# A change to a kernel

A Trainium2 kernel in raw Bass for eight cores. Each change is traced through the code before it is run; then its result is given, and at the end why.

## The inputs

From the reference program:

~~~python
kernel_name = 'mk_macaron_d1_jaxref_1024_be56a3'
def setup_inputs(seed: int = 0):
    np.random.seed(seed)
    _w = jnp.asarray
    def _L0_attn_setup():
        import jax, jax.numpy as jnp
        import numpy as np
        EMBED_DIM = 1024
        key = jax.random.key(seed)
        ks = jax.random.split(key, 9)
        s = 1.0 / np.sqrt(EMBED_DIM)
        d = EMBED_DIM
        return {'x': jax.random.normal(ks[0], (4, 2048, d), dtype=jnp.float32), 'Wq': jax.random.normal(ks[1], (d, d), dtype=jnp.float32) * s, 'bq': jnp.zeros((d,), dtype=jnp.float32), 'Wk': jax.random.normal(ks[2], (d, d), dtype=jnp.float32) * s, 'bk': jnp.zeros((d,), dtype=jnp.float32), 'Wv': jax.random.normal(ks[3], (d, d), dtype=jnp.float32) * s, 'bv': jnp.zeros((d,), dtype=jnp.float32), 'Wo': jax.random.normal(ks[4], (d, d), dtype=jnp.float32) * s, 'bo': jnp.zeros((d,), dtype=jnp.float32)}
    _L0_attn_in = _L0_attn_setup()
    def _L0_ffn_setup():
        import jax, jax.numpy as jnp
        import numpy as np
        B, S, D_MODEL, D_HIDDEN = (4, 2048, 1024, 4096)
        def act_quant(x):
            scale = 127.0 / jnp.clip(jnp.max(jnp.abs(x), axis=-1, keepdims=True), 1e-05)
            return jnp.clip(jnp.round(x * scale), -128, 127) / scale
        def weight_quant(w):
            scale = 1.0 / jnp.clip(jnp.mean(jnp.abs(w)), 1e-05)
            return jnp.clip(jnp.round(w * scale), -1, 1) / scale
        def bit_linear(x, w):
            xq = x + jax.lax.stop_gradient(act_quant(x) - x)
            wq = w + jax.lax.stop_gradient(weight_quant(w) - w)
            return jnp.einsum('bsd,hd->bsh', xq, wq)
        def depthwise_conv1d(x_bcl, w, b):
            y = jax.lax.conv_general_dilated(x_bcl, w, window_strides=(1,), padding=[(1, 1)], dimension_numbers=('NCH', 'OIH', 'NCH'), feature_group_count=x_bcl.shape[1])
            return y + b[None, :, None]
        key = jax.random.key(seed)
        ks = jax.random.split(key, 5)
        lim1 = 1.0 / np.sqrt(D_MODEL)
        lim2 = 1.0 / np.sqrt(D_HIDDEN)
        limc = 1.0 / np.sqrt(3.0)
        return {'x': jax.random.normal(ks[0], (B, S, D_MODEL), dtype=jnp.float32), 'w1': jax.random.uniform(ks[1], (D_HIDDEN, D_MODEL), jnp.float32, -lim1, lim1), 'conv_w': jax.random.uniform(ks[2], (D_HIDDEN, 1, 3), jnp.float32, -limc, limc), 'conv_b': jax.random.uniform(ks[3], (D_HIDDEN,), jnp.float32, -limc, limc), 'w2': jax.random.uniform(ks[4], (D_MODEL, D_HIDDEN), jnp.float32, -lim2, lim2)}
    _L0_ffn_in = _L0_ffn_setup()
    _d = {
        "L0_attn_x": _L0_attn_in["x"],
        "L0_attn_Wq": _L0_attn_in["Wq"],
        "L0_attn_bq": _L0_attn_in["bq"],
        "L0_attn_Wk": _L0_attn_in["Wk"],
        "L0_attn_bk": _L0_attn_in["bk"],
        "L0_attn_Wv": _L0_attn_in["Wv"],
        "L0_attn_bv": _L0_attn_in["bv"],
        "L0_attn_Wo": _L0_attn_in["Wo"],
        "L0_attn_bo": _L0_attn_in["bo"],
        "L0_ffn_w1": _L0_ffn_in["w1"],
        "L0_ffn_conv_w": _L0_ffn_in["conv_w"],
        "L0_ffn_conv_b": _L0_ffn_in["conv_b"],
        "L0_ffn_w2": _L0_ffn_in["w2"],
    }
    _x0 = _d["L0_attn_x"]
    _d["L0_attn_x"] = jax.random.normal(jax.random.fold_in(jax.random.key(seed), 1), (16, 2048, 1024), dtype=_x0.dtype)
    del _x0
    return _d
~~~

## The kernel

This version passes the check below. Parts that the changes do not touch are left out, as marked.

~~~python
import math
import dataclasses
import numpy as np
import ml_dtypes
import concourse.bass as bass
import concourse.mybir as mybir
from concourse.bass_utils import run_bass_kernel_spmd
F32 = mybir.dt.float32
BF16 = mybir.dt.bfloat16
ALU = mybir.AluOpType
ACT = mybir.ActivationFunctionType
AX = mybir.AxisListType
M1 = 12582912.0
M2 = 6755399441055744.0
S, D, H, NSEQ, TG = 2048, 1024, 4096, 2, 512
NT = S * NSEQ
NDC, NHC, NKC, NKG = D // 128, H // 128, S // 128, S // 512
NG, GPS, TPG = NT // TG, S // TG, TG // 128
NE = 2 * (GPS - 1) * NSEQ
NM, NK2, NY, LAG = 3, 20, 36, 14
# ... lines 21 to 24 left out
        self.sem = nc.alloc_semaphore(name)
# ... lines 26 to 29 left out
    def after(self, *key):
        self.n += 1
        self.now[key] = self.n
        return self.sem, 1
    def after_dma(self, *key):
        self.n += 16
        self.now[key] = self.n
        return self.sem, 16
    def also(self, *key):
        self.now[key] = self.n
    def at(self, *key):
        return self.sem, 1 if self.known is None else self.known[key]
    def so_far(self):
        return self.sem, self.n
# ... lines 44 to 47 left out
    def wait_ge(self, sem, value):
        if value > self.seen.get(id(sem), 0):
            self.e.wait_ge(sem, value)
            self.seen[id(sem)] = value
# ... lines 52 to 57 left out
        self.top = 0
        self.uid = 0
    def take(self, name, cols, dtype):
        n = cols * (4 if dtype == F32 else 2)
        n = (n + 63) // 64 * 64
        assert self.top + n <= self.size, (name, self.top, n, self.size)
        self.uid += 1
        t = self.nc.alloc_sbuf_tensor_at(f'c{self.uid}_{name}', [128, cols], dtype,
                                         offset=self.addr + self.top)
        self.top += n
        return t.ap()
# ... lines 69 to 106 left out
def before_in_tmp(pair):
    return max((m for m in range(max(0, pair - 6), pair) if not on_vector(m) and m % 2 == pair % 2), default=None)
# ... lines 109 to 114 stand in the diff
ON_ACT = (3, 7, 11, 15)
SUM_W2 = {2: 7, 5: 0, 7: 1, 9: 2, 11: 3, 13: 4, 15: 5, 16: 6}
def build(known):
# ... lines 118 to 121 left out
    d_x = dram('x_in', [NT, D], F32, 'ExternalInput')
# ... lines 123 to 130 left out
    d_out = dram('out', [NT, D], F32, 'ExternalOutput')
    d_x1 = dram('x1d', [NT, D], F32)
    d_x2 = dram('x2d', [NT, D], F32)
# ... lines 134 to 137 left out
    pma = [nc.alloc_psum_tensor(f'pma{i}', [128, 1024], F32).ap() for i in range(2)]
    po = nc.alloc_psum_tensor('po', [128, 1024], F32).ap()
    pmx = nc.alloc_psum_tensor('pmx', [128, 512], F32).ap()
    pst = nc.alloc_psum_tensor('pst', [128, 512], F32).ap()
# ... lines 142 to 144 left out
    ptk = pst.bitcast(BF16)
    sb = Sbuf(nc)
    ident = sb.take('ident', 128, BF16)
    onesr = sb.take('onesr', 128, F32)
    onesc = sb.take('onesc', 1, F32)
    magic = sb.take('magic', 1, F32)
# ... lines 151 to 159 left out
        sb.top = floor
# ... lines 161 to 172 left out
    f_sq = sb.take('F_sq', D, F32)
    f_k1tm = f_sq.bitcast(BF16)[:, 0:D]
    f_xe = sb.take('F_xe', D, F32)
    f_abs = [f_xe[:, i * TG:(i + 1) * TG] for i in range(2)]
    k1e_at = sb.top
    f_k1e = sb.take('F_k1e', NDC * NE, BF16)
    f_g1e = sb.take('F_g1e', NE, F32)
    f_ln = sb.take('F_ln', 48, F32)
# ... lines 181 to 193 left out
        return place[:, n % 2 * 2048:(n % 2 + 1) * 2048]
    sb.top = ffn_end
# ... lines 196 to 207 stand in the diff
    a_m = [over(16 * i, 'a_m' + 'hl'[i], NDC * D, BF16) for i in range(2)]
    a_vo = [over(32 + 16 * i, 'a_vo' + 'hl'[i], NDC * D, BF16) for i in range(2)]
    p_acc = [over(4 * i, f'p_acc{i}', D, F32) for i in range(2)]
    r_P = [over(4 * i, 'r_P' + 'hl'[i], S, BF16) for i in range(2)]
    r_PT = [over(8 + 4 * i, 'r_PT' + 'hl'[i], S, BF16) for i in range(2)]
    r_x = [over(16 + 4 * i, f'r_x{i}', D, F32) for i in range(2)]
# ... lines 214 to 228 left out
    def signal(name):
        return Sig(nc, name, known)
    ld_const, ld_m2 = signal('ld_const'), signal('ld_m2')
    ld_w1 = [signal(f'ld_w1_{n}') for n in range(16)]
    ld_w2 = [signal(f'ld_w2_{n}') for n in range(8)]
    st_m1 = [signal(f'st_m1_{i}') for i in range(NM)]
    st_m2 = signal('st_m2')
    ld_m1 = [signal(f'ld_m1_{i}') for i in range(NM)]
    ld_x = [signal(f'ld_x{i}') for i in range(2)]
    ld_r, ld_e = signal('ld_r'), signal('ld_e')
    ld_b, ld_mv = signal('ld_b'), signal('ld_mv')
# ... lines 240 to 245 stand in the diff
    st_mv = signal('st_mv')
    st_q = [signal('st_q0'), signal('st_q1')]
    sum_done, wtr_done = signal('sum_done'), signal('wtr_done')
    mm1_done, mm2_done = signal('mm1_done'), signal('mm2_done')
    prod_done, at_tr = signal('prod_done'), signal('at_tr')
    v_done, q_done = signal('v_done'), signal('q_done')
# ... lines 252 to 280 stand in the diff
                if i < 6:
                    q.wait_ge(*act_done.at(run, 'sq', n, i - 2))
                else:
# ... lines 284 to 289 stand in the diff
            if c >= NM:
                q.wait_ge(*mm1_done.at(run, 2 * (c - NM) + 1))
# ... lines 292 to 309 stand in the diff
            if run == 0 and G == 0:
                weight_transfers(q, m1_pair)
            if p + 1 < NG:
# ... lines 313 to 320 left out
                if t == 15:
# ... lines 322 to 327 stand in the diff
            if G >= 0 and G % 2 and G // 2 + NM < NG * NHC // 2:
                m1_pair(G // 2 + NM)
# ... lines 330 to 333 left out
            if quad(G) and quad(G)[2] == 1:
                g, a, _ = quad(G)
                n = 4 * g + a
                if n:
                    q.wait_ge(*pool_done.at(run, 'out', n - 1))
                q.e.dma_start(out=f_xr, in_=src[n * 128:(n + 1) * 128, :]).then_inc(*ld_r.after_dma(run, n))
            if quad(G - 2) and quad(G - 2)[2] == 7:
                g, a, _ = quad(G - 2)
# ... lines 342 to 347 stand in the diff
        q.wait_ge(*st_out.at(run, n))
    def weight_transfers(q, m1_pair):
        def w2_piece(t):
            place = q_place[W2_PLACE[t]]
            q.e.dma_start(out=place, in_=d_w['w2'][t * 128:(t + 1) * 128, :]).then_inc(*ld_w2[t].after_dma('w2'))
# ... lines 353 to 393 left out
    def key_loads(q, s):
# ... lines 395 to 404 left out
        for hl in range(2):
            q.e.dma_start(out=a_vo[hl], in_=d_vo[hl]).then_inc(*ld_vo.after_dma(s))
        for i in range(2, 4):
            key_load(q, s, i)
        q.wait_ge(*pv_done.at(s - 1, NKC - 1))
        q.wait_ge(*st_x[(NKC - 1) % 2].at('a', s - 1, NKC - 1))
        q.wait_ge(*st_x[(NKC - 2) % 2].at('a', s - 1, NKC - 2))
        for hl in range(2):
# ... lines 413 to 419 stand in the diff
                q.wait_ge(*v_done.at(s, NKC - 1))
                q.wait_ge(*st_mv.at('m'))
            if i % 4 == 0:
                for n in (2, 3):
                    q.wait_ge(*st_q[n % 2].at(s, i + n))
            if i >= 2:
# ... lines 426 to 458 stand in the diff
                weight_matmuls(q)
            if 0 <= p < NG:
                g, j = p, t
                if j == 0:
                    q.wait_ge(*act_done.at(run, 'k1', g, 3))
                    q.wait_ge(*pool_done.at(run, 'edges', g))
# ... lines 465 to 467 left out
                for h in range(2):
                    for dc in range(NDC):
                        ins = q.e.matmul(pma[G % 2][:, 255 + 257 * h:512 + 257 * h],
# ... lines 471 to 474 left out
            if 1 <= p <= NG:
                if t == 2:
# ... lines 477 to 480 left out
                    for a in range(TPG):
                        ins = q.e.transpose(pst[:, a * 128:(a + 1) * 128], mx[:, a * 128:(a + 1) * 128], identf)
                    ins.then_inc(*ffn_tr.after(run, 'mx', p - 1))
                if t == 3:
                    q.wait_ge(*vec_done.at(run, 's2', p - 1))
# ... lines 486 to 494 stand in the diff
                        q.wait_ge(*act_done.at(run, 'g1e'))
                    q.wait_ge(*vec_done.at(run, 'g1', n))
                    for a in range(TPG):
                        ins = spread(pst[:, a * 128:(a + 1) * 128], f_ln[:, 36 + a:37 + a], 128)
                    ins.then_inc(*ffn_tr.after(run, 'g1', n))
                if t in (14, 16, 18, 20):
# ... lines 501 to 503 left out
                    for dc in range(NDC):
                        ins = q.e.transpose(ptk[:, dc * 128:(dc + 1) * 128], f_k1tm[:, dc * 128:(dc + 1) * 128], ident)
                    ins.then_inc(*ffn_tr.after(run, 'k1', n, i))
            if quad(G):
# ... lines 508 to 513 left out
                for j in range(4 * k, 4 * k + 4):
                    pair = g * NHC + a // 2 * 16 + j // 2
                    q.wait_ge(*(vec_done if on_vector(pair) else act_done).at(run, 'k2', pair))
                    for e in range(2):
                        lo = k2_at(g, j, a // 2) + a % 2 * 128
                        ins = q.e.matmul(po[:, e * 512:(e + 1) * 512].rearrange('p (c n) -> p c n', c=4),
                                         f_k2[:, lo:lo + 128], blocks(f_m2T, 4 * e * H + j * 128, H, 4, 128),
                                         start=j == 0, stop=j == NHC - 1)
                ins.then_inc(*mm2_done.after(run, G))
            if run == 0 and G in P_HIGH[0:NDC]:
# ... lines 524 to 529 stand in the diff
            q.e.matmul(po[:, 0:1], onesc.to_broadcast([128, 128]), q_acc, start=True, stop=True
                       ).then_inc(*sum_done.after(w))
            for n in range(16):
# ... lines 533 to 537 left out
                for c in range(16):
                    ins = q.e.transpose(q_ptr[n % 2][:, c * 128:(c + 1) * 128], q_mq[n % 2][:, c * 128:(c + 1) * 128],
# ... lines 540 to 599 left out
        for dc in range(NDC):
# ... lines 601 to 616 left out
    def key_matmuls(q, s):
# ... lines 618 to 631 left out
        def queries(n):
# ... lines 633 to 637 left out
            for dc in range(NDC):
                ins = three(q, psc[2 + n % 2], cols(a_m, dc * D + c * 128, 128),
# ... lines 640 to 643 left out
        for i in range(NKC):
# ... lines 645 to 647 left out
            if i >= 4:
                for n in range(2 * i - 8, 2 * i - 6):
# ... lines 650 to 656 stand in the diff
            elif g == 0:
                q.wait_ge(*vec_done.at('l V', s, NKC - 2))
            elif g >= 2:
                q.wait_ge(*vec_done.at('l Q', s, 4 * NDC - 4 + g))
            for dc in range(NDC):
                ins = three(q, psc[g], cols(r_q[i % 2], dc * 128, 128), cols(a_K, dc * S + g * 512, 512),
                            dc == 0, dc == NDC - 1)
            ins.then_inc(*sc_done.after(s, i, g))
# ... lines 665 to 670 stand in the diff
            else:
                q.wait_ge(*(vec_done if n % 2 else act_done).at('l T', s, NKC - 1, n))
            for c in range(8):
                lo = half * 1024 + c * 128
                ins = q.e.transpose(ptr[n % 2][:, c * 128:(c + 1) * 128], r_P[hl][:, lo:lo + 128], ident)
            ins.then_inc(*at_tr.after('r', s, n))
        def values(i):
            q.wait_ge(*act_done.at('r T', s, 4 * i + 2))
# ... lines 679 to 684 stand in the diff
            ins.then_inc(*pv_done.after(s, i))
        for i in range(NKC + 1):
            if i < NKC:
                q.wait_ge(*ld_q[i % 2].at(s, i))
            for g in range(NKG):
                if i < NKC:
                    scores(i, g)
                if i:
                    if g == 0:
                        transposes(i - 1, 0)
# ... lines 695 to 700 stand in the diff
                values(i - 1)
    def vector_program(q):
        v = q.e
        def own():
            q.wait_ge(*vec_done.so_far())
        q.wait_ge(*ld_const.at('all'))
# ... lines 707 to 712 left out
        v.tensor_scalar(kap, kap, M2, M2, ALU.add, ALU.subtract).then_inc(*vec_done.after())
        own()
# ... lines 715 to 727 stand in the diff
                       ).then_inc(*vec_done.after(w, 'red', n))
    def weight_vectors(q):
        v = q.e
        def scale(w, last):
            q.wait_ge(*act_done.at(w, 'red', last))
            q.wait_ge(*vec_done.so_far())
# ... lines 734 to 780 left out
    def ffn_vectors(q, run):
        v = q.e
        def ln(n):
# ... lines 784 to 795 stand in the diff
            v.tensor_tensor(col(24), col(16), col(20), ALU.mult).then_inc(*vec_done.after())
            q.wait_ge(*vec_done.so_far())
# ... lines 798 to 815 stand in the diff
            n = p + 1
            if run == 0 and p < 0 and t % 2 == 0 and t // 2 < 16 - len(ON_ACT):
                weight_sum(q, 'w1', next(summed))
# ... lines 819 to 850 left out
            if n < NG:
                if t in (1, 3, 7, 9):
                    i = (1, 3, 7, 9).index(t)
                    q.wait_ge(*act_done.at(run, 'sum', n, i))
                    v.tensor_scalar(f_ln[:, i:i + 1], f_ln[:, i:i + 1], -1.0 / D, None, ALU.mult
                                    ).then_inc(*vec_done.after(run, 'mean', n, i))
                if t in (2, 4, 8, 10):
                    i = (2, 4, 8, 10).index(t)
                    q.wait_ge(*act_done.at(run, 'sq', n, i))
                    v.reduce_max(f_ln[:, 8 + i:9 + i], f_sq, AX.X).then_inc(*vec_done.after(run, 'sqmax', n, i))
                if t == 10:
# ... lines 862 to 871 stand in the diff
            if 0 <= p < NG:
                y = y_tile(p, t)
                q.wait_ge(*act_done.at(run, 'tap', G))
                v.scalar_tensor_tensor(y, two(pma[G % 2][:, 256:768]), convc[1][:, t:t + 1], y, ALU.mult, ALU.add
# ... lines 876 to 879 left out
            if quantised(G) and on_vector(pair_of(G)):
# ... lines 881 to 883 left out
                v.tensor_tensor(y, y, s2, ALU.mult).then_inc(*vec_done.after(run, 'scaled', pair))
                q.wait_ge(*mm2_done.at(run, k2_free(pair)))
# ... lines 886 to 891 stand in the diff
                split_low(q, P_HIGH.index(G - 1))
            if run == 0 and G - 3 in P_HIGH[0:NDC]:
                m = P_HIGH.index(G - 3)
                n = 2 * m + 1
                q.wait_ge(*at_tr.at(n))
# ... lines 897 to 950 left out
        dc, h = divmod(n % (2 * NDC), 2)
# ... lines 952 to 969 left out
        v.scalar_tensor_tensor(x, x, 1.0, a_ub, ALU.mult, ALU.mult, accum_out=st[:, 6:7]
                               ).then_inc(*vec_done.after())
# ... lines 972 to 976 left out
    def key_vectors(q, s):
# ... lines 978 to 984 left out
        for i in range(NKC):
# ... lines 986 to 990 left out
            v.tensor_tensor(a_V[1][:, i * D:(i + 1) * D], v_bank(i), a_V[0][:, i * D:(i + 1) * D], ALU.subtract
                            ).then_inc(*vec_done.after('l V', s, i))
            if i >= 4:
                for n in range(2 * i - 8, 2 * i - 6):
# ... lines 995 to 1001 stand in the diff
            for g in range(NKG):
                q.wait_ge(*sc_done.at(s, i, g))
                v.reduce_max(st[:, g:g + 1], psc[g], AX.X).then_inc(*vec_done.after())
            q.wait_ge(*vec_done.so_far())
            v.reduce_max(st[:, 4:5], st[:, 0:4], AX.X).then_inc(*vec_done.after())
            q.wait_ge(*vec_done.so_far())
# ... lines 1008 to 1040 left out
        for i in range(NKC + 1):
# ... lines 1042 to 1046 left out
                split(i)
            if s + 1 < NSEQ and i >= NKC - 1:
# ... lines 1049 to 1054 stand in the diff
        a = q.e
        for n in range(16):
# ... lines 1057 to 1085 stand in the diff
            if run == 0 and p < 0 and t in (4, 11, 17, 23):
                weight_abs(q, 'w1', ON_ACT[(4, 11, 17, 23).index(t)])
# ... lines 1088 to 1104 left out
            if quantised(G - 1):
                g, h, m = quantised(G - 1)
                pair = g * NHC + h * 16 + m
                if not on_vector(pair):
# ... lines 1109 to 1111 left out
                    a.activation(f_k2[:, pair % NK2 * 512:(pair % NK2 + 1) * 512], f_tmp[pair % 2], ACT.Identity,
                                 bias=nmagic).then_inc(*act_done.after(run, 'k2', pair))
            if n < NG:
                if t in (0, 2, 6, 8):
# ... lines 1116 to 1122 stand in the diff
                    i = (1, 3, 7, 9).index(t)
                    q.wait_ge(*vec_done.at(run, 'mean', n, i))
                    a.activation(f_sq, f_x[i % 2], ACT.Square, bias=f_ln[:, i:i + 1], accum_out=f_ln[:, 4 + i:5 + i]
                                 ).then_inc(*act_done.after(run, 'sq', n, i))
# ... lines 1127 to 1132 stand in the diff
                        q.wait_ge(*vec_done.at(run, 'hs', NHC * (n - 1) - 1))
                    a.activation(f_g1bc[n % 2][:, 1:1 + TG], pst, ACT.Copy).then_inc(*act_done.after(run, 'g1bc', n))
                if t in (14, 16, 18, 20):
                    i = (t - 14) // 2
                    q.wait_ge(*ffn_tr.at(run, 'k1', n, i))
# ... lines 1138 to 1145 left out
            if quad(G) and quad(G)[2] == 7:
                g, i, _ = quad(G)
                m = 4 * g + i
                q.wait_ge(*mm2_done.at(run, G))
                if m:
                    q.wait_ge(*st_out.at(run, m - 1))
                else:
                    q.wait_ge(*pool_done.at(run, 'k1e'))
                for h in range(2):
                    a.activation(f_out[:, h * 512:(h + 1) * 512], po[:, h * 512:(h + 1) * 512], ACT.Copy,
                                 scale=f_f[g % 2][:, i:i + 1]).then_inc(*act_done.after(run, 'out', m))
# ... lines 1157 to 1162 stand in the diff
                m = P_HIGH.index(G - 3)
                n = 2 * m
                q.wait_ge(*at_tr.at(n))
                a.activation(blocks(p_w['o'][0], m * 128, D, NDC, 128), eight(ptr[0]), ACT.Copy
                             ).then_inc(*act_done.after('p T', n))
# ... lines 1168 to 1172 left out
        q.e.activation(q_junk, half_piece(w, n), ACT.Abs, accum_out=q_red[w][:, n:n + 1]
                       ).then_inc(*act_done.after(w, 'red', n))
# ... lines 1175 to 1191 left out
        hi, _ = split_to(m)
# ... lines 1193 to 1228 left out
        dc, h = divmod(n % (2 * NDC), 2)
        hi, _ = cols(a_m if n >= 2 * NDC else a_vo, dc * D + h * 512, 512)
# ... lines 1231 to 1238 left out
        a.activation(l_junk, x, ACT.Copy, accum_out=st[:, 0:1]).then_inc(*act_done.after('l sum', s, i))
        q.wait_ge(*vec_done.at('l mean', s, i))
        a.activation(l_junk, x, ACT.Square, bias=st[:, 1:2], accum_out=st[:, 2:3]
                     ).then_inc(*act_done.after('l sq', s, i))
# ... lines 1243 to 1252 left out
    def key_scalars(q, s):
# ... lines 1254 to 1271 left out
        for i in range(NKC):
# ... lines 1273 to 1277 left out
            a.activation(a_V[0][:, i * D:(i + 1) * D], v_bank(i), ACT.Copy).then_inc(*act_done.after('l V', s, i))
            if i >= 4:
                for n in range(2 * i - 8, 2 * i - 6):
# ... lines 1281 to 1287 stand in the diff
            q.wait_ge(*at_tr.at('r', s, n))
            if i:
                q.wait_ge(*pv_done.at(s, i - 1))
            lo = b % 2 * 1024
            a.activation(r_PT[b // 2][:, lo:lo + 1024], ptr[n % 2], ACT.Copy).then_inc(*act_done.after('r T', s, n))
        for i in range(NKC + 1):
            if i:
                transposed(i - 1, 0)
                transposed(i - 1, 2)
            if i < NKC:
                st = r_st[i % 2]
                q.wait_ge(*vec_done.at('bias', s, i))
                if i >= 2:
                    q.wait_ge(*vec_done.at('r lo', s, i - 2))
                else:
                    q.wait_ge(*st_mv.at('m'))
                for g in range(NKG):
                    a.activation(r_e[i % 2][:, g * 512:(g + 1) * 512], psc[g], ACT.Exp, bias=st[:, 6:7], scale=SC,
                                 accum_out=st[:, 8 + g:9 + g]).then_inc(*act_done.after('exp', s, i, g))
            if s + 1 < NSEQ and i >= NKC - 1:
# ... lines 1308 to 1336 stand in the diff
            if quantised(G) and not on_vector(pair_of(G)):
# ... lines 1338 to 1343 left out
                v.tensor_tensor(two(tmp), y, s2, ALU.mult).then_inc(*pool_done.after(run, 'scaled', pair))
# ... lines 1345 to 1350 stand in the diff
                    q.wait_ge(*ld_x[i % 2].at(run, n, 4 + i))
                    q.wait_ge(*vec_done.at(run, 'c9', n))
                    x = f_x[i % 2]
                    v.tensor_scalar(x, x, f_ln[:, i:i + 1], f_ln[:, 32 + i:33 + i], ALU.add, ALU.mult
                                    ).then_inc(*pool_done.after(run, 'xk', n, i))
                if t == 22:
# ... lines 1357 to 1361 left out
                    for side, c in ((0, 0), (1, W1 - 1)):
                        k, b = edge(n, side), f_k1[n % 2]
                        to, g1 = blocks(b, c, W1, NDC, 1), f_g1bc[n % 2][:, c:c + 1]
# ... lines 1365 to 1367 left out
                        else:
                            v.tensor_copy(to, blocks(f_k1e, k, NE, NDC, 1)).then_inc(*pool_done.after())
                            v.tensor_copy(g1, f_g1e[:, k:k + 1]).then_inc(*pool_done.after())
                    pool_done.also(run, 'edges', n)
            if quad(G - 1) and quad(G - 1)[2] == 7:
                g, i, _ = quad(G - 1)
                m = 4 * g + i
# ... lines 1375 to 1380 stand in the diff
        block.vector(lambda e: vector_program(Queue(e)))
        block.scalar(lambda e: scalar_program(Queue(e)))
        block.gpsimd(lambda e: pool_program(Queue(e)))
    return nc, {s.name: s.now for s in signals}
def build_core():
    _, known = build({})
# ... lines 1387 to 1426 left out
~~~

## The check

Each version is built for the chip and then run in the instruction-level simulator with its race detector on. The run must end, and the outputs must be finite and agree with the reference within bounds. A version can fail by a data race, a semaphore race, a deadlock, NaN or inf, wrong values, a read of memory that it has not written, or a refusal by the build. The simulator fills memory that was never written with NaN and refuses most reads of bytes that still belong to an earlier tile. The race detector takes semaphore waits and drains, with what follows from them, as order. Queue order serves between TensorE's matmuls and transposes, except in the row-tile case below; on another engine it does not order a compute instruction's write after an earlier compute instruction's read, whatever the distance. It also counts as data races, when nothing orders them, two engines on one PSUM bank and 32-partition quadrant, reads included; two matmuls from different row tiles of one tiling mode into one bank and quadrant; and two Pool instructions in which different Q7 cores both read or both write the same 16 partitions, the cores being counted from each operand's start partition. A wait on an engine's compute instruction covers its earlier compute instructions. Most reads of SBUF or PSUM bytes last written under another tensor's name are refused, padding included.

## Change 1, to the kernel above

~~~diff
--- before.py
+++ after.py
@@ -109,6 +109,9 @@
 DRAIN = NHC * NG
 P_LOAD = [DRAIN + 1] * 2 + [DRAIN + 7 + 4 * m for m in range(6)] + [DRAIN + 36, DRAIN + 37] + [DRAIN + 38] * 2 + [None] * 20
 P_HIGH = [DRAIN + 5 + 4 * m for m in range(8)] + [DRAIN + 38 + m for m in range(4)]
+SP_STEPS = {5: 3, 7: 2, 9: 3, 11: 2, 15: 1}
+ROW_STEPS = {4: 3, 6: 2, 8: 3, 10: 2, 12: 1, 14: 1, 16: 9}
+PE_STEPS = {4: 1, 6: 2, 8: 2, 10: 2, 12: 2}
 KEY_AT = 24
 W1_PLACE = (4, 5, 1, 6, 2, 7, 3, 0)
 W2_PLACE = (4, 5, 1, 6, 2, 7, 3, 8)
@@ -196,12 +199,14 @@
     a_c = sb.take('a_c', NDC, F32)
     a_s0 = sb.take('a_s0', 1, F32)
     a_r = sb.take('a_r', NKC, F32)
+    r_st = [sb.take(f'r_st{i}', 16, F32) for i in range(2)]
+    f_le = sb.take('F_le', 48, F32)
+    sb.top -= 192
     p_b = {w: sb.take(f'p_b{w}', NDC, F32) for w in 'qkv'}
     p_bs = [sb.take(f'p_bs{hl}', NDC, BF16) for hl in 'hl']
     p_bb = sb.take('p_bb', NDC + 1, F32)
     sb.top = k1e_at
     l_st = [sb.take(f'l_st{i}', 8, F32) for i in range(2)]
-    r_st = [sb.take(f'r_st{i}', 16, F32) for i in range(2)]
     def over(kb, name, n, dtype):
         sb.top = floor + kb * 1024
         return sb.take(name, n, dtype)
@@ -240,6 +245,7 @@
     ld_p = [signal(f'ld_p{i}') for i in range(4)]
     ld_q = [signal('ld_q0'), signal('ld_q1')]
     ld_l = [signal('ld_l0'), signal('ld_l1')]
+    ld_rx = [signal('ld_rx0'), signal('ld_rx1')]
     ld_vo = signal('ld_vo')
     st_x = [signal(f'st_x{i}') for i in range(2)]
     st_out = signal('st_out')
@@ -252,29 +258,25 @@
     sc_done, pv_done = signal('sc_done'), signal('pv_done')
     ffn_tr = signal('ffn_tr')
     vec_done, act_done, pool_done = signal('vec_done'), signal('act_done'), signal('pool_done')
-    bar = signal('bar')
-    signals = [ld_const, *ld_w1, *ld_w2, *st_m1, st_m2, ld_m2, *ld_m1, *ld_x, ld_r, ld_e, ld_b, ld_mv, *ld_p, *ld_q, *ld_l, ld_vo, *st_x, st_out, st_mv, *st_q,
+    signals = [ld_const, *ld_w1, *ld_w2, *st_m1, st_m2, ld_m2, *ld_m1, *ld_x, ld_r, ld_e, ld_b, ld_mv, *ld_p, *ld_q, *ld_l, *ld_rx, ld_vo, *st_x, st_out, st_mv, *st_q,
                sum_done, wtr_done, mm1_done, mm2_done, prod_done, at_tr, v_done, q_done, sc_done, pv_done, ffn_tr,
-               vec_done, act_done, pool_done, bar]
-    loads = [ld_const, *ld_w2, *st_m1, st_m2, ld_m2, *ld_m1, *ld_x, ld_r, ld_e, ld_b, ld_mv, *ld_p, *ld_q, *ld_l, ld_vo, st_out]
-    stores = [*ld_w1, *st_x, st_mv, *st_q]
-    def barrier(q, who, k):
-        for s in loads if who == 'y' else stores if who == 's' else ():
-            if s.n:
-                q.wait_ge(*s.so_far())
-        q.e.drain().then_inc(*bar.after(who, k))
-        q.e.wait_ge(bar.sem, 5 * k)
+               vec_done, act_done, pool_done]
+    def steps(head, n):
+        for _ in range(n):
+            next(head)
     def sync_program(q):
         q.e.dma_start(out=ident, in_=d_ident).then_inc(*ld_const.after_dma('ident'))
         for i in range(3):
             q.e.dma_start(out=convc[i], in_=d_cw[i]).then_inc(*ld_const.after_dma('cw', i))
         q.e.dma_start(out=convb, in_=d_cb).then_inc(*ld_const.after_dma('all'))
-        ffn_loads(q, 0, d_x, d_x1)
+        for _ in ffn_loads(q, 0, d_x, d_x1):
+            pass
+        head = ffn_loads(q, 1, d_x2, d_out)
         for s in range(NSEQ):
             key_loads(q, s)
-            row_loads(q, s)
-        barrier(q, 'y', 1)
-        ffn_loads(q, 1, d_x2, d_out)
+            row_loads(q, s, head)
+        for _ in head:
+            pass
     def ffn_loads(q, run, src, dst):
         def x_tile(n, i):
             if i >= 2:
@@ -284,6 +286,8 @@
                     q.wait_ge(*vec_done.at(run, 'k1', n, i - 6))
             elif n:
                 q.wait_ge(*vec_done.at(run, 'k1', n - 1, i + 2))
+            elif run:
+                q.wait_ge(*vec_done.at('l r', NSEQ - 1, NKC - 2 + i))
             r = n * TG + i % 4 * 128
             q.e.dma_start(out=f_x[i % 2], in_=src[r:r + 128, :]).then_inc(*ld_x[i % 2].after_dma(run, n, i))
         def m1_pair(c):
@@ -292,18 +296,18 @@
             j = 2 * c % NHC
             q.e.dma_start(out=f_m1T[c % NM], in_=d_mT['w1'][:, j * D:(j + 2) * D]
                           ).then_inc(*ld_m1[c % NM].after_dma(run, c))
-        for s in range(NSEQ):
-            for b in range(1, GPS):
-                e, r = 2 * (s * (GPS - 1) + b - 1), s * S + b * TG - 1
-                q.e.dma_start(out=f_xe[e:e + 2, :], in_=src[r:r + 2, :]).then_inc(*ld_e.after_dma(run))
         x_tile(0, 0)
         x_tile(0, 1)
-        if run:
-            for c in range(NM):
-                m1_pair(c)
         for G in range(-NHC, LAST):
             p, t = divmod(G, NHC)
-            if run and G == -NHC + 20:
+            if run and G == -NHC + 12:
+                q.wait_ge(*sc_done.at(NSEQ - 1, NKC - 1, NKG - 1))
+                for c in range(NM):
+                    m1_pair(c)
+            if run and G == 0:
+                q.wait_ge(*pv_done.at(NSEQ - 1, NKC - 1))
+                for i in range(2):
+                    q.wait_ge(*st_x[i].at('a', NSEQ - 1, NKC - 2 + i))
                 for i in range(4):
                     q.e.dma_start(out=f_m2T[:, i * 8 * D:(i + 1) * 8 * D],
                                   in_=d_mT['w2'][:, i * 8 * D:(i + 1) * 8 * D]).then_inc(*ld_m2.after_dma(run))
@@ -322,6 +326,14 @@
                     x_tile(p + 1, 6)
                 if t == 17:
                     x_tile(p + 1, 7)
+            if G == -NHC + 10:
+                if run:
+                    q.wait_ge(*st_x[0].at('a', NSEQ - 1, 12))
+                    q.wait_ge(*st_q[0].at(NSEQ - 1, 14))
+                for s in range(NSEQ):
+                    for b in range(1, GPS):
+                        e, r = 2 * (s * (GPS - 1) + b - 1), s * S + b * TG - 1
+                        q.e.dma_start(out=f_xe[e:e + 2, :], in_=src[r:r + 2, :]).then_inc(*ld_e.after_dma(run))
             if t == 24 and p + 2 < NG:
                 x_tile(p + 2, 0)
                 x_tile(p + 2, 1)
@@ -342,6 +354,8 @@
                 n = 4 * g + a
                 q.wait_ge(*pool_done.at(run, 'out', n))
                 q.e.dma_start(out=dst[n * 128:(n + 1) * 128, :], in_=f_out).then_inc(*st_out.after_dma(run, n))
+            if G < 0:
+                yield
         n = 4 * NG - 1
         q.wait_ge(*pool_done.at(run, 'out', n))
         q.e.dma_start(out=dst[n * 128:(n + 1) * 128, :], in_=f_out).then_inc(*st_out.after_dma(run, n))
@@ -413,7 +427,7 @@
             q.e.dma_start(out=a_m[hl], in_=d_m[hl]).then_inc(*ld_mv.after_dma(s))
         for i in range(4, NKC):
             key_load(q, s, i)
-    def row_loads(q, s):
+    def row_loads(q, s, head):
         for i in range(NKC):
             t = s * NKC + i
             if i == 0:
@@ -426,33 +440,30 @@
                 q.wait_ge(*sc_done.at(s, i - 2, NKG - 1))
             for hl in range(2):
                 q.e.dma_start(out=r_q[i % 2][hl], in_=d_q[hl][t]).then_inc(*ld_q[i % 2].after_dma(s, i))
+            if s == NSEQ - 1 and i in SP_STEPS:
+                steps(head, SP_STEPS[i])
             if i >= 2:
                 q.wait_ge(*st_x[i % 2].at('a', s, i - 2))
             elif i == 0:
                 q.wait_ge(*q_done.at(s, 4 * NDC - 1))
-            q.e.dma_start(out=r_x[i % 2], in_=d_x1[t * 128:(t + 1) * 128, :]).then_inc(*ld_x[i % 2].after_dma('r', s, i))
+            q.e.dma_start(out=r_x[i % 2], in_=d_x1[t * 128:(t + 1) * 128, :]).then_inc(*ld_rx[i % 2].after_dma('r', s, i))
             if s == 0 and i == 2:
                 for n in range(2):
                     key_load(q, 1, n)
     def tensor_program(q):
         q.wait_ge(*ld_const.at('all'))
-        ffn_matmuls(q, 0)
+        for _ in ffn_matmuls(q, 0):
+            pass
+        head = ffn_matmuls(q, 1)
         product_matmuls(q)
         for s in range(NSEQ):
             key_matmuls(q, s)
-            row_matmuls(q, s)
-        barrier(q, 't', 1)
-        ffn_matmuls(q, 1)
+            row_matmuls(q, s, head)
+        for _ in head:
+            pass
     def ffn_matmuls(q, run):
         def spread(dst, col, n):
             return q.e.matmul(dst, col.to_broadcast([n, 128]), identf[0:n, 0:n], start=True, stop=True)
-        q.wait_ge(*pool_done.at(run, 'k1e'))
-        for dc in range(NDC):
-            ins = q.e.transpose(ptk[:, dc * NE:(dc + 1) * NE], f_k1tm[0:NE, dc * 128:(dc + 1) * 128],
-                                ident[0:NE, 0:NE])
-        ins.then_inc(*ffn_tr.after(run, 'k1e'))
-        q.wait_ge(*act_done.at(run, 'k1e'))
-        spread(pst[:, 0:NE], f_ln[0:NE, 47:48], NE).then_inc(*ffn_tr.after(run, 'g1e'))
         for G in range(-NHC, LAST):
             p, t = divmod(G, NHC)
             if run == 0 and G == 0:
@@ -486,9 +497,21 @@
                     for a in range(TPG):
                         ins = spread(pst[:, a * 128:(a + 1) * 128], f_s2[:, 12 + a:13 + a], 128)
                     ins.then_inc(*ffn_tr.after(run, 's2', p - 1))
+            if G == -NHC + 11:
+                if run:
+                    q.wait_ge(*vec_done.at('r T', NSEQ - 1, 4 * NKC - 5))
+                q.wait_ge(*pool_done.at(run, 'k1e'))
+                for dc in range(NDC):
+                    ins = q.e.transpose(ptk[:, dc * NE:(dc + 1) * NE], f_k1tm[0:NE, dc * 128:(dc + 1) * 128],
+                                        ident[0:NE, 0:NE])
+                ins.then_inc(*ffn_tr.after(run, 'k1e'))
+                q.wait_ge(*act_done.at(run, 'k1e'))
+                spread(pst[:, 0:NE], f_le[0:NE, 47:48], NE).then_inc(*ffn_tr.after(run, 'g1e'))
             n = p + 1
             if n < NG:
                 if t == 12:
+                    if run and n == 0:
+                        q.wait_ge(*vec_done.at('r T', NSEQ - 1, 4 * NKC - 1))
                     if n >= 2:
                         q.wait_ge(*act_done.at(run, 's2bc', n - 2))
                     else:
@@ -524,6 +547,8 @@
                 product_transposes(q, P_HIGH.index(G))
             if run == 0 and G == DRAIN + 41:
                 output_bias(q)
+            if G < 0:
+                yield
     def weight_matmuls(q):
         for w in ('w1', 'w2'):
             q.wait_ge(*vec_done.at(w, 'sum'))
@@ -650,7 +675,7 @@
                     queries(n)
         for n in range(2 * NKC - 8, 2 * NKC):
             queries(n)
-    def row_matmuls(q, s):
+    def row_matmuls(q, s, head):
         def scores(i, g):
             if i:
                 q.wait_ge(*act_done.at('exp', s, i - 1, g))
@@ -665,6 +690,8 @@
         def transposes(i, b):
             hl, half = divmod(b, 2)
             n = 4 * i + b
+            if (s, i, b) == (NSEQ - 1, NKC - 1, 1):
+                q.wait_ge(*act_done.at(1, 'g1e'))
             q.wait_ge(*vec_done.at('r lo' if hl else 'r hi', s, i))
             if n >= 2:
                 q.wait_ge(*(vec_done if n % 2 else act_done).at('r T', s, n - 2))
@@ -679,6 +706,8 @@
             q.wait_ge(*vec_done.at('r T', s, 4 * i + 3))
             q.wait_ge(*(vec_done.at('x2', s, i - 1) if i else vec_done.at('l V', s, NKC - 1)))
             for kc in range(NKC):
+                if (s, i) == (NSEQ - 1, NKC - 1) and kc in PE_STEPS:
+                    steps(head, PE_STEPS[kc])
                 for h in range(2):
                     ins = three(q, po[:, h * 512:(h + 1) * 512], cols(r_PT, kc * 128, 128),
                                 cols(a_V, kc * D + h * 512, 512), kc == 0, kc == NKC - 1)
@@ -695,6 +724,8 @@
                         transposes(i - 1, 1)
                     elif g < 3:
                         transposes(i - 1, g + 1)
+            if (s, i) == (NSEQ - 1, NKC - 1):
+                steps(head, 12)
             if i == NKC and s + 1 < NSEQ:
                 key_transposes(q, s + 1, 0)
             if i:
@@ -715,13 +746,15 @@
         v.tensor_scalar(magic, kap, (M2 - M1) / 2.0, M1, ALU.mult, ALU.add).then_inc(*vec_done.after())
         own()
         v.tensor_scalar(nmagic, magic, -1.0, None, ALU.mult).then_inc(*vec_done.after())
-        ffn_vectors(q, 0)
+        for _ in ffn_vectors(q, 0):
+            pass
+        head = ffn_vectors(q, 1)
         product_vectors(q)
         for s in range(NSEQ):
             key_vectors(q, s)
-            row_vectors(q, s)
-        barrier(q, 'v', 1)
-        ffn_vectors(q, 1)
+            row_vectors(q, s, head)
+        for _ in head:
+            pass
     def weight_sum(q, w, n):
         q.wait_ge(*(ld_w1[n].at('w1') if w == 'w1' else ld_w2[n // 2].at('w2')))
         q.e.reduce_sum(q_red[w][:, n:n + 1], half_piece(w, n), AX.X, apply_absolute_value=True
@@ -784,12 +817,12 @@
             return f_ln[:, n:n + 4]
         def ln_scales(rows, c, *key):
             def col(n):
-                return f_ln[0:rows, n:n + c]
+                return (f_le if key[0] == 'e' else f_ln)[0:rows, n:n + c]
             q.wait_ge(*vec_done.so_far())
             v.tensor_scalar(col(4), col(4), 1.0 / D, 1e-5, ALU.mult, ALU.add).then_inc(*vec_done.after(run, 'var', *key))
         def ln_rest(rows, c, *key):
             def col(n):
-                return f_ln[0:rows, n:n + c]
+                return (f_le if key[0] == 'e' else f_ln)[0:rows, n:n + c]
             q.wait_ge(*act_done.at(run, 'sd', *key))
             v.reciprocal(col(20), col(12)).then_inc(*vec_done.after())
             q.wait_ge(*vec_done.so_far())
@@ -798,18 +831,11 @@
             v.tensor_scalar(col(24), col(24), 1e-5, None, ALU.max).then_inc(*vec_done.after())
             q.wait_ge(*vec_done.so_far())
             v.reciprocal(col(28), col(24)).then_inc(*vec_done.after())
-            g1 = f_ln[0:rows, 47:48] if key[0] == 'e' else col(36)
+            g1 = f_le[0:rows, 47:48] if key[0] == 'e' else col(36)
             v.tensor_scalar(g1, col(24), 1.0 / 127.0, None, ALU.mult).then_inc(*vec_done.after(run, 'g1', *key))
             q.wait_ge(*vec_done.so_far())
             v.scalar_tensor_tensor(col(32), col(28), 127.0, col(20), ALU.mult, ALU.mult
                                    ).then_inc(*vec_done.after(run, 'c9', *key))
-        e = slice(0, NE)
-        q.wait_ge(*act_done.at(run, 'sum', 'e'))
-        v.tensor_scalar(f_ln[e, 0:1], f_ln[e, 0:1], -1.0 / D, None, ALU.mult).then_inc(*vec_done.after(run, 'mean', 'e'))
-        q.wait_ge(*act_done.at(run, 'sq', 'e'))
-        v.reduce_max(f_ln[e, 8:9], f_sq[e, :], AX.X).then_inc(*vec_done.after())
-        ln_scales(NE, 1, 'e')
-        ln_rest(NE, 1, 'e')
         summed = iter([n for n in range(16) if n not in ON_ACT])
         for G in range(-NHC, LAST):
             p, t = divmod(G, NHC)
@@ -862,10 +888,21 @@
                     ln_scales(128, 4, n)
                 if t == 11:
                     ln_rest(128, 4, n)
+                if G == -NHC + 11:
+                    e = slice(0, NE)
+                    q.wait_ge(*act_done.at(run, 'sum', 'e'))
+                    v.tensor_scalar(f_le[e, 0:1], f_le[e, 0:1], -1.0 / D, None, ALU.mult
+                                    ).then_inc(*vec_done.after(run, 'mean', 'e'))
+                    q.wait_ge(*act_done.at(run, 'sq', 'e'))
+                    v.reduce_max(f_le[e, 8:9], f_sq[e, :], AX.X).then_inc(*vec_done.after())
+                    ln_scales(NE, 1, 'e')
+                    ln_rest(NE, 1, 'e')
                 if t in (13, 15, 17, 19):
                     i = (t - 13) // 2
                     if i:
                         q.wait_ge(*ffn_tr.at(run, 'k1', n, i - 1))
+                    elif n == 0:
+                        q.wait_ge(*ffn_tr.at(run, 'k1e'))
                     q.wait_ge(*pool_done.at(run, 'xk', n, i))
                     v.tensor_scalar(f_k1tm, f_x[i % 2], magic, magic, ALU.add, ALU.subtract
                                     ).then_inc(*vec_done.after(run, 'k1', n, i))
@@ -886,6 +923,8 @@
                 q.wait_ge(*vec_done.at(run, 'scaled', pair))
                 v.tensor_scalar(two(f_k2[:, pair % NK2 * 512:(pair % NK2 + 1) * 512]), y, magic, magic, ALU.add,
                                 ALU.subtract).then_inc(*vec_done.after(run, 'k2', pair))
+            if G < 0:
+                yield
             if run == 0 and G == DRAIN + 4:
                 bias_vectors(q)
             if run == 0 and G - 1 in P_HIGH:
@@ -995,7 +1034,7 @@
                     query(n)
         for n in range(2 * NKC - 8, 2 * NKC):
             query(n)
-    def row_vectors(q, s):
+    def row_vectors(q, s, head):
         v = q.e
         def softmax(i):
             st = r_st[i % 2]
@@ -1049,6 +1088,8 @@
                 if i == NKC:
                     key_copy(q, s + 1, 0)
                 key_norm(q, s + 1, i - NKC + 1)
+            if s == NSEQ - 1 and i in ROW_STEPS:
+                steps(head, ROW_STEPS[i])
             if i:
                 out(i - 1)
     def scalar_program(q):
@@ -1057,29 +1098,33 @@
             a.dma_start(out=half_piece('w1', n).rearrange('p (t d) -> p t d', t=2),
                         in_=d_w['w1'][n * 256:(n + 1) * 256, :].rearrange('(t p) d -> p t d', p=128)
                         ).then_inc(*ld_w1[n].after_dma('w1'))
-        ffn_scalars(q, 0)
+        for _ in ffn_scalars(q, 0):
+            pass
+        head = ffn_scalars(q, 1)
         product_scalars(q)
         for s in range(NSEQ):
             key_scalars(q, s)
-            row_scalars(q, s)
-        barrier(q, 's', 1)
-        ffn_scalars(q, 1)
+            row_scalars(q, s, head)
+        for _ in head:
+            pass
     def ffn_scalars(q, run):
         a = q.e
-        e = slice(0, NE)
-        q.wait_ge(*ld_e.at(run))
-        a.activation(f_sq[e, :], f_xe[e, :], ACT.Copy, accum_out=f_ln[e, 0:1]).then_inc(*act_done.after(run, 'sum', 'e'))
-        q.wait_ge(*vec_done.at(run, 'mean', 'e'))
-        a.activation(f_sq[e, :], f_xe[e, :], ACT.Square, bias=f_ln[e, 0:1], accum_out=f_ln[e, 4:5]
-                     ).then_inc(*act_done.after(run, 'sq', 'e'))
-        q.wait_ge(*vec_done.at(run, 'var', 'e'))
-        a.activation(f_ln[e, 12:20].rearrange('p (c n) -> p c n', c=2)[:, :, 0:1],
-                     f_ln[e, 4:12].rearrange('p (c n) -> p c n', c=2)[:, :, 0:1], ACT.Sqrt
-                     ).then_inc(*act_done.after(run, 'sd', 'e'))
-        q.wait_ge(*ffn_tr.at(run, 'k1e'))
-        a.activation(f_k1e, ptk[:, 0:NDC * NE], ACT.Copy).then_inc(*act_done.after(run, 'k1e'))
-        q.wait_ge(*ffn_tr.at(run, 'g1e'))
-        a.activation(f_g1e, pst[:, 0:NE], ACT.Copy).then_inc(*act_done.after(run, 'g1e'))
+        def edges():
+            e = slice(0, NE)
+            q.wait_ge(*ld_e.at(run))
+            q.wait_ge(*vec_done.at(run, 'sqmax', 0, 3))
+            a.activation(f_sq[e, :], f_xe[e, :], ACT.Copy, accum_out=f_le[e, 0:1]).then_inc(*act_done.after(run, 'sum', 'e'))
+            q.wait_ge(*vec_done.at(run, 'mean', 'e'))
+            a.activation(f_sq[e, :], f_xe[e, :], ACT.Square, bias=f_le[e, 0:1], accum_out=f_le[e, 4:5]
+                         ).then_inc(*act_done.after(run, 'sq', 'e'))
+            q.wait_ge(*vec_done.at(run, 'var', 'e'))
+            a.activation(f_le[e, 12:20].rearrange('p (c n) -> p c n', c=2)[:, :, 0:1],
+                         f_le[e, 4:12].rearrange('p (c n) -> p c n', c=2)[:, :, 0:1], ACT.Sqrt
+                         ).then_inc(*act_done.after(run, 'sd', 'e'))
+            q.wait_ge(*ffn_tr.at(run, 'k1e'))
+            a.activation(f_k1e, ptk[:, 0:NDC * NE], ACT.Copy).then_inc(*act_done.after(run, 'k1e'))
+            q.wait_ge(*ffn_tr.at(run, 'g1e'))
+            a.activation(f_g1e, pst[:, 0:NE], ACT.Copy).then_inc(*act_done.after(run, 'g1e'))
         for G in range(-NHC, LAST):
             p, t = divmod(G, NHC)
             n = p + 1
@@ -1116,7 +1161,8 @@
                     i = (0, 2, 6, 8).index(t)
                     q.wait_ge(*ld_x[i % 2].at(run, n, i))
                     q.wait_ge(*vec_done.at(run, 'sqmax', n, i - 1) if i else
-                              ffn_tr.at(run, 'k1', n - 1, 3) if n else pool_done.at(run, 'k1e'))
+                              ffn_tr.at(run, 'k1', n - 1, 3) if n else at_tr.at('l', NSEQ - 1, NKC - 1, 1) if run else
+                              ld_x[0].at(run, n, 0))
                     a.activation(f_sq, f_x[i % 2], ACT.Copy, accum_out=f_ln[:, i:i + 1]
                                  ).then_inc(*act_done.after(run, 'sum', n, i))
                 if t in (1, 3, 7, 9):
@@ -1127,6 +1173,8 @@
                 if t == 10:
                     q.wait_ge(*vec_done.at(run, 'var', n))
                     a.activation(f_ln[:, 12:20], f_ln[:, 4:12], ACT.Sqrt).then_inc(*act_done.after(run, 'sd', n))
+                if G == -NHC + 11:
+                    edges()
                 if t == 12:
                     q.wait_ge(*ffn_tr.at(run, 'g1', n))
                     if n >= 2:
@@ -1157,6 +1205,8 @@
             if 0 <= p < NG:
                 q.wait_ge(*vec_done.at(run, 'y', G))
                 a.activation(y_tile(p, t), y_tile(p, t), ACT.Silu).then_inc(*act_done.after(run, 'silu', G))
+            if G < 0:
+                yield
             if run == 0 and G in P_HIGH:
                 split_high(q, P_HIGH.index(G))
             if run == 0 and G - 3 in P_HIGH[0:NDC]:
@@ -1281,7 +1331,7 @@
                     query(n)
         for n in range(2 * NKC - 8, 2 * NKC):
             query(n)
-    def row_scalars(q, s):
+    def row_scalars(q, s, head):
         a = q.e
         def transposed(i, b):
             n = 4 * i + b
@@ -1308,29 +1358,28 @@
                 if i == NKC:
                     key_copy_scalars(q, s + 1, 0)
                 key_norm_scalars(q, s + 1, i - NKC + 1)
+            if s == NSEQ - 1 and i in ROW_STEPS:
+                steps(head, ROW_STEPS[i])
             if i:
                 t = s * NKC + i - 1
                 q.wait_ge(*vec_done.at('x2', s, i - 1))
                 a.dma_start(out=d_x2[t * 128:(t + 1) * 128, :], in_=r_x[(i - 1) % 2]
                             ).then_inc(*st_x[(i - 1) % 2].after_dma('a', s, i - 1))
     def pool_program(q):
-        ffn_pool(q, 0)
+        for _ in ffn_pool(q, 0):
+            pass
+        head = ffn_pool(q, 1)
         q.wait_ge(*act_done.at('p ob'))
         for s in range(NSEQ):
             for i in range(NKC):
-                q.wait_ge(*ld_x[i % 2].at('r', s, i))
+                q.wait_ge(*ld_rx[i % 2].at('r', s, i))
                 q.e.tensor_tensor(r_x[i % 2], r_x[i % 2], a_ob, ALU.add).then_inc(*pool_done.after('xb', s, i))
-        barrier(q, 'p', 1)
-        ffn_pool(q, 1)
+                if (s, i) == (NSEQ - 1, NKC - 2):
+                    steps(head, 12)
+        for _ in head:
+            pass
     def ffn_pool(q, run):
         v = q.e
-        e = slice(0, NE)
-        q.wait_ge(*vec_done.at(run, 'c9', 'e'))
-        v.tensor_scalar(f_xe[e, :], f_xe[e, :], f_ln[e, 0:1], f_ln[e, 32:33], ALU.add, ALU.mult
-                        ).then_inc(*pool_done.after())
-        q.wait_ge(*pool_done.so_far())
-        v.tensor_scalar(f_k1tm[e, :], f_xe[e, :], magic[e, :], magic[e, :], ALU.add, ALU.subtract
-                        ).then_inc(*pool_done.after(run, 'k1e'))
         for G in range(-NHC, LAST):
             p, t = divmod(G, NHC)
             n = p + 1
@@ -1345,6 +1394,14 @@
                 q.wait_ge(*pool_done.at(run, 'scaled', pair))
                 v.tensor_scalar(tmp, tmp, magic, onesc, ALU.add, ALU.mult
                                 ).then_inc(*pool_done.after(run, 'k2', pair))
+            if G == -NHC + 11:
+                e = slice(0, NE)
+                q.wait_ge(*vec_done.at(run, 'c9', 'e'))
+                v.tensor_scalar(f_xe[e, :], f_xe[e, :], f_le[e, 0:1], f_le[e, 32:33], ALU.add, ALU.mult
+                                ).then_inc(*pool_done.after())
+                q.wait_ge(*pool_done.so_far())
+                v.tensor_scalar(f_k1tm[e, :], f_xe[e, :], magic[e, :], magic[e, :], ALU.add, ALU.subtract
+                                ).then_inc(*pool_done.after(run, 'k1e'))
             if n < NG:
                 if t in (12, 14, 16, 18):
                     i = (t - 12) // 2
@@ -1375,6 +1432,8 @@
                 q.wait_ge(*act_done.at(run, 'out', m))
                 q.wait_ge(*ld_r.at(run, m))
                 v.tensor_tensor(f_out, f_out, f_xr, ALU.add).then_inc(*pool_done.after(run, 'out', m))
+            if G < 0:
+                yield
     with nc.Block() as block:
         block.sync(lambda e: sync_program(Queue(e)))
         block.tensor(lambda e: tensor_program(Queue(e)))
~~~

### Trace

1. Hunks in order.
 - Step tables `SP_STEPS`, `ROW_STEPS`, `PE_STEPS`.
 - `r_st` moves from `k1e_at` to after `a_r`. New `f_le` (48 F32) sits under `p_b`.
 - New semaphores `ld_rx`. `bar` and `barrier` are removed.
 - The ffn functions become generators yielding once per `G < 0`. The run-1 `head` is advanced inside the last sequence's row phase.
 - Sync: x tiles wait on `'l r'`, the `f_xe` load moves to t=10, m1 pairs to t=12, `f_m2T` to G=0.
 - PE: edge transposes move to t=11, with a wait on `act_done.at(1, 'g1e')` before transpose (15,1). Twelve steps run at i=15 and nine inside the last `values`.
 - Vector, scalar and pool: edge work moves to t=11 and uses `f_le`. The steps are spliced into the row loops.

2. Space. `r_st` adds 2 x 64 = 128 bytes. `f_le` takes 192 and `sb.top -= 192` gives them back. `p_b` then takes 3 x 64 = 192, exactly the same bytes. The growth is 128 bytes.

3. Names in `f_le`. Is any column read before it is written under that name? Column 0 comes from the `sum` accumulation, 4 from `sq`, 8 from `reduce_max`. Sqrt reads columns 4 and 8 and writes 12 and 16. Then 20, 24, 28, 47 and 32 are written before Pool reads 0 and 32 and PE reads 47. All are written in each run, so the sharing with `p_b` gives no stale read of `f_le`. The last reads of `p_b` are left out.

4. Moved `f_k1e`. NDC*NE bf16 is 8*12*2 = 192 bytes at `k1e_at`. It covers `l_st` (128 bytes) and, before the change, part of `r_st`. With `r_st` moved, the row statistics are clear of it.

5. `f_xe` rows in run 1. For the last sequence, b=3 gives r = 2048+1535, in row tiles 11 and 12. The load waits for `st_x[0].at('a', 1, 12)`. Tile 11 was awaited on sync at i=13 through `st_x[i % 2].at('a', s, i - 2)`. So the DRAM read follows both stores.

6. Step numbers. A generator's first `next` runs G=-32 (t=0) up to its yield.
 - Vector and scalar: 3 steps at i=4 (t=0..2), 2 at i=6 (t=3,4), 3 at i=8 (t=5..7), 2 at i=10 (t=8,9), 1 at i=12 (t=10), 1 at i=14 (t=11), 9 at i=16 (t=12..20).
 - Sync: 3+2+3+2 = 10 by i=11, then t=10 at i=15.
 - PE: t=0..11 at i=15 after its g loop, then 1+2+2+2+2 = 9 more, t=12..20.
 - Pool: t=0..11 after `xb` 14.

7. Can scalar's t=11 get its inputs? Scalar at i=14 runs `edges()`, which first waits for `ld_e.at(1)`. Sync reaches that load at i=15, having needed `sc_done(1, 13, 3)` and `st_x[0]` for 12, which scalar issued at i=13. So `ld_e` arrives. `sqmax` (0,3) came from vector t=10 at i=12. Vector's t=11 at i=14 supplies `mean`, `var` and `c9` against scalar's `sum`, `sq` and `sd`. Pool reaches `k1e` after `xb` 14, whose load needs only store 12. This part progresses.

8. What does `edges()` wait for next? `q.wait_ge(*ffn_tr.at(run, 'k1e'))`. PE issues that at `G == -NHC + 11`, the twelfth step, placed under `if (s, i) == (NSEQ - 1, NKC - 1): steps(head, 12)`. That line follows the whole g loop of i=15. So before it, PE must issue `scores(15, 0..3)` and `transposes(14, 0..3)`.

9. What do those need? `scores(15, g)` waits for `act_done.at('exp', s, 14, g)`. Scalar issues the exponentials of i=14 before its steps at i=14, so these are met. `transposes(14, 0)` is n=56 and waits for scalar `'r T'` 54, which is `transposed(13, 2)`, issued at the top of scalar i=14. That is met too.

10. `transposes(14, 2)` is called at g=1 through `elif g < 3: transposes(i - 1, g + 1)`. There n = 4*14+2 = 58, which is even, so `q.wait_ge(*(vec_done if n % 2 else act_done).at('r T', s, n - 2))` is a wait for scalar `'r T'` 56. That is `transposed(14, 0)`, which `row_scalars` issues only at the top of i=15, from `if i: transposed(i - 1, 0)`.

11. Does scalar reach i=15 first? Its i=14 body runs the transposed copies of 13, the exponentials of 14, then `steps(head, ROW_STEPS[14])`, then the store of row 13. The one step is t=11, containing `edges()`, and the yield comes after it. Scalar is held at the `ffn_tr` wait inside i=14. PE is held at n=58 waiting for an `act_done` value beyond it. The cycle is: scalar `edges` → PE `k1e` → PE queue order behind transpose 58 → scalar `'r T'` 56 → scalar queue order behind `edges`.

12. Could a wait be elided? `Queue.wait_ge` skips only values already seen. The highest `act_done` value PE can have seen here is an exponential of i=14, lower than `'r T'` 56, whose increment is counted after the edge instructions. On scalar, run 1's `'k1e'` is the first run-1 count of `ffn_tr`, since PE steps t=0..10 with p=-1 issue no such transposes. Neither wait is skipped. PE's own guard `vec_done.at('r T', NSEQ - 1, 4 * NKC - 5)` is n=59, so it also expects transposes of row 14 to be finished first, confirming the order read in step 8.

13. Could another engine release it? `'r T'` 56 is a scalar activation, and `ffn_tr` is raised by PE alone. Vector leaves t=11 without needing PE and then stalls on row 14's transposes. Pool and sync raise neither semaphore.

14. Remaining places.
 - Vector's first k1 write of `f_k1tm` at t=13 waits for `ffn_tr` `'k1e'`, closing the overwrite of the edge rows.
 - Pool's `f_k1tm` write follows `c9` `'e'`, after vector's `reduce_max` of `f_sq`.
 - Scalar's edge Copy into `f_sq` waits for `sqmax` (0,3), which closes the read by vector.
 - `ld_rx` replaces `ld_x` for row loads in both the printed load and Pool's printed wait.
 - The placement of the `f_m1T` and `f_x` overlays is left out.

15. Run 0 has the same edge code without row work between. PE's t=11 there has nothing held by scalar before it, so run 0 proceeds.

16. Weighing: the cycle in steps 8 to 13 rests on printed lines and holds on every schedule. It is met in the last sequence's rows 14 and 15, before any of the overlapped run-1 matmuls. No printed line gives a race earlier. The forecast is a deadlock between the scalar engine and the tensor engine.

Verdict before the run: it deadlocks (chance of passing: 4 in 100).

### Result

The version deadlocked.

~~~text
DeadlockException: Deadlock detected!
simulate(): machine quiescent with 5 timeline(s) still parked — deadlock:
  Core 0: ACT waits for PE, PE waits for ACT.
  Core 0: ACT is stuck at I-39447 (EventSemaphore, just before kernel.py:1125): ffn_tr (Sem166) is 58 and must be >= 59. PE I-21077 (Matmult, kernel.py:505) would add 1, but comes 75 instructions after I-21002, where PE is stuck; 57 more instructions would add to it.
  Core 0: PE is stuck at I-21002 (EventSemaphore, just before kernel.py:702): act_done (Sem168) is 1761 and must be >= 1764. ACT I-39448 (Activation, kernel.py:1125) would add 1, but comes 1 instruction after I-39447, where ACT is stuck; 1187 more instructions would add to it.
  Core 0: PL is stuck at I-43323 (EventSemaphore, just before kernel.py:1376): ld_rx1 (Sem148) is 240 and must be >= 256. SP I-1030 (DMACopy, kernel.py:449) would add 16, but comes 1 instruction after I-1029, where SP is stuck.
  Core 0: SP is stuck at I-1029 (EventSemaphore, just before kernel.py:449): st_x1 (Sem151) is 224 and must be >= 240. ACT I-39452 (DMACopy, kernel.py:1366) would add 16, but comes 5 instructions after I-39447, where ACT is stuck; 1 more instruction would add to it.
  Core 0: DVE is stuck at I-32951 (EventSemaphore, just before kernel.py:1079): at_tr (Sem161) is 202 and must be >= 204. PE I-21010 (Matmult, kernel.py:702) would add 1, but comes 8 instructions after I-21002, where PE is stuck; 5 more instructions would add to it.
~~~

## Trying a fix

Steps 10 and 11 found it. ACT needs `ffn_tr` 59, the edge `k1e`, now 58. PE needs `act_done` 1764, `'r T'` 56, now 1761; `k1e` and `g1e` are counted between. `ROW_STEPS[14]` puts scalar's `k1e` wait in t=11 ahead of row 14's transposed copies: with PE's steps where they are, that wait must follow `'r T'` 56.

~~~diff
--- before.py
+++ after.py
@@ -111,5 +111,5 @@
 P_HIGH = [DRAIN + 5 + 4 * m for m in range(8)] + [DRAIN + 38 + m for m in range(4)]
 SP_STEPS = {5: 3, 7: 2, 9: 3, 11: 2, 15: 1}
-ROW_STEPS = {4: 3, 6: 2, 8: 3, 10: 2, 12: 1, 14: 1, 16: 9}
+ROW_STEPS = {4: 3, 6: 2, 8: 3, 10: 2, 12: 1, 15: 1, 16: 9}
 PE_STEPS = {4: 1, 6: 2, 8: 2, 10: 2, 12: 2}
 KEY_AT = 24
~~~

At i=15 scalar has issued `'r T'` 56 and 58 and row 15's exponentials before `edges()`, so PE can leave its g loop and issue `k1e`. Vector runs t=11 before `out(14)`, and Pool needs only `c9`. PE gets `g1e` before transpose (15,1). Step totals stay 21. The main risk is a race over left-out overlays of `f_k1`, `f_x` or `f_m1T`, which the deadlock could have hidden; the closed cycle outweighs it. Chance of passing: 77 in 100.

The patched version passed the check.

The pass confirms that the cycle is gone and that no second fault stood behind it. The patch cures the fault: with `15: 1` the wait in `edges()` comes after the copies that the tensor engine needs. It gives up one row of head start for t=11 on scalar and vector, edge statistics included, and keeps the rest of the overlap. No other printed place needs mending. The patched version was not run on a chip.

## Why change 1 failed

Deciding rule, from the code and the message: a wait holds everything later in its engine's program. Before the change the same wait stood ahead of run 1's loop, after `barrier`, with no row work queued behind it. A chip would hang as well: the Trainium skill's hang-debugging page names unsatisfiable semaphore waits as a cause, and the circle lies in the program itself.

The trace in hindsight. The forecast was right. Steps 8 to 11 decided it, and they hold.

Recounted: n = 4*14+2 = 58 needs `'r T'` 56. Run 0 gives 2 + 8*5 + 8*2 = 58 counts of `ffn_tr`, so run 1's `'k1e'` is 59, as step 12 needs. `st_x1` at 224 fits step 11: row 13's store sits behind the block.

Step 3 left the last reads of `p_b` open and step 14 the `f_m1T` and `f_x` overlays, on left-out lines. The failing run does not settle all of them; the patched version, which keeps both, passes the check.

To carry over. When one phase's steps are spliced into another phase's loops on several engines, list for each spliced wait what its engine issues afterwards, and check that the producer can reach its increment without any of it.
